# A change to a kernel

A Trainium2 kernel in raw Bass. Each change is traced through the code before it is run; then its result is given, and at the end why.

## The reference

~~~python
import numpy as np
import jax
import jax.numpy as jnp
def _softmax(x, axis=-1):
    return jax.nn.softmax(x, axis=axis)
def _gelu(x):
    return jax.nn.gelu(x, approximate=True)
def _silu(x):
    return jax.nn.silu(x)
def _sigmoid(x):
    return jax.nn.sigmoid(x)
def _layernorm(x, axis=-1, eps=1e-05):
    m = jnp.mean(x, axis=axis, keepdims=True)
    v = jnp.var(x, axis=axis, keepdims=True)
    return (x - m) / jnp.sqrt(v + eps)
def _scatter_add(tgt, idx, src, axis=0):
    return tgt.at[idx].add(src)
def _segment_sum(src, seg, n):
    return jax.ops.segment_sum(src, seg, n)
kernel_name = 'mk_adj_resnorm_d1_adj_r2_c579a3'
def setup_inputs(seed: int=0):
    np.random.seed(seed)
    _w = jnp.asarray
    def _rec_inputs():
        import jax
        import jax.numpy as jnp
        _gk = jax.random.key(seed)
        x = -0.0002928 + 1 * jax.random.normal(jax.random.fold_in(_gk, 1), (4096, 256), jnp.float32)
        _a = jax.random.bernoulli(jax.random.fold_in(_gk, 2), 0.00195312, (4096, 4096))
        _a = jnp.logical_or(_a, jnp.swapaxes(_a, -1, -2))
        _a = jnp.logical_or(_a, jnp.eye(4096, dtype=bool))
        _af = _a.astype(jnp.float32)
        _af = _af * jax.random.uniform(jax.random.fold_in(_gk, 3), (4096, 4096), jnp.float32, 0.05, 5.41998)
        adj = _af
        return (x, adj)
    x, adj = _rec_inputs()
    def _L0_gnn_setup():
        import jax, jax.numpy as jnp
        import numpy as np
        N = 4096
        D = 256
        EPS = 1e-12
        key = jax.random.key(seed)
        k1, k2 = jax.random.split(key)
        cur = jax.random.normal(k1, (N, D), dtype=jnp.float32)
        incidence_m = jax.random.normal(k2, (N, N), dtype=jnp.float32)
        return {'cur': cur, 'incidence_m': incidence_m}
    _L0_gnn_all = _L0_gnn_setup()
    _L0_gnn_in = {k: v for k, v in _L0_gnn_all.items() if k in ()}
    del _L0_gnn_all
    return {'x': x, 'adj': adj}
def reference(x, adj):
    import jax
    import jax.numpy as jnp
    def _L0_gnn_ref(cur, incidence_m):
        import jax, jax.numpy as jnp
        import numpy as np
        N = 4096
        D = 256
        EPS = 1e-12
        mask = incidence_m > 0
        head = jax.lax.stop_gradient(mask.astype(incidence_m.dtype))
        head = head / jnp.maximum(jnp.sqrt(jnp.sum(head * head, axis=-1, keepdims=True)), EPS)
        inc = incidence_m + head
        edge_fea = inc @ cur
        edge_degree = jnp.sum(inc, axis=-1, keepdims=True)
        return edge_fea / edge_degree
    x = _layernorm(x + _L0_gnn_ref(x, adj), axis=-1)
    return x
_drawn_inputs = setup_inputs
def setup_inputs(seed=0):
    import zlib
    import numpy as np
    out = dict(_drawn_inputs(seed))
    spreads = {}
    factors = {}
    for name, (base, spread) in spreads.items():
        noise = np.random.default_rng([zlib.crc32(name.encode()), seed]).standard_normal(out[name].shape)
        drawn = base * np.exp(spread * noise) if base else spread * noise
        out[name] = jnp.asarray(drawn.astype(out[name].dtype))
    for name, factor in factors.items():
        out[name] = (out[name] * factor).astype(out[name].dtype)
    return out
~~~

## The kernel

This version passes the check below.

~~~python
import concourse.bass as bass
from concourse import mybir
from contextlib import ExitStack
def gnn_resnorm_kernel(nc: bass.Bass, x: bass.AP, adj: bass.AP, out: bass.AP):
    fp32 = mybir.dt.float32
    bf16 = mybir.dt.bfloat16
    ALU = mybir.AluOpType
    ACT = mybir.ActivationFunctionType
    P = 128
    N, D = x.shape
    TILES = N // P
    SQ = 32
    G = P // SQ
    COLS = N // G
    B = COLS // SQ
    EPS = 1e-5
    SIGN_SCALE = 2.0 ** 60
    SIGN_BIAS = -2.0 ** -90
    SLOT = 16 * G
    adj_v = adj.rearrange("(t q r) (g c) -> t g r q c", q=G, r=SQ, g=G)
    x_v = x.rearrange("(g b j) d -> g j b d", g=G, j=SQ)
    x_rows = x.rearrange("(t p) d -> t p d", p=P)
    out_rows = out.rearrange("(t p) d -> t p d", p=P)
    ctx = ExitStack()
    with ctx:
        def sb(name, shape, dt):
            return ctx.enter_context(nc.sbuf_tensor(name, shape, dt))
        def pb(name, shape, dt):
            return ctx.enter_context(nc.psum_tensor(name, shape, dt))
        def sem(name):
            return ctx.enter_context(nc.semaphore(name))
        raw = sb("raw", [P, 2, G, COLS], fp32)
        inc = sb("inc", [P, G, COLS], fp32)
        incT = sb("incT", [P, 2, B, G, SQ], fp32)
        xk = sb("xk", [P, B, D], fp32)
        xres = sb("xres", [P, 2, D], fp32)
        sign_out = sb("sign_out", [P, 2, COLS], bf16)
        sign_sum = sb("sign_sum", [P, 2, G], fp32)
        count = sb("count", [P, 2, G], fp32)
        norm = sb("norm", [P, 2, G], fp32)
        deg_part = sb("deg_part", [P, 2, G], fp32)
        half = sb("half", [P, G], fp32)
        minus_half = sb("minus_half", [P, 1], fp32)
        sign_bias = sb("sign_bias", [P, 1], fp32)
        quad_sum = sb("quad_sum", [P, P], fp32)
        own_quarter = sb("own_quarter", [P, G], fp32)
        deg_pick = sb("deg_pick", [P, G], fp32)
        deg = sb("deg", [P, 1], fp32)
        rdeg = sb("rdeg", [P, 1], fp32)
        y = sb("y", [P, 2, D], fp32)
        stats = sb("stats", [P, 6], fp32)
        stats_seen = sb("stats_seen", [P, 1], fp32)
        mean_var = sb("mean_var", [P, 2, 2], fp32)
        var_eps = sb("var_eps", [P, 2], fp32)
        rstd = sb("rstd", [P, 2], fp32)
        result = sb("result", [P, 2, D], fp32)
        scaled = [pb(f"scaled{i}", [P, COLS], fp32) for i in range(2)]
        edge = [pb(f"edge{i}", [P, 512], fp32) for i in range(2)]
        count_ps = pb("count_ps", [P, 512], fp32)
        deg_ps = pb("deg_ps", [P, 512], fp32)
        raw_in = [[sem(f"raw_in{s}{q}") for q in range(G)] for s in range(2)]
        xk_in = sem("xk_in")
        xres_in = [sem(f"xres_in{s}") for s in range(2)]
        consts_ready = sem("consts_ready")
        const_step = sem("const_step")
        signs_ready = sem("signs_ready")
        count_summed = sem("count_summed")
        count_ready = sem("count_ready")
        norm_ready = sem("norm_ready")
        scaled_ready = sem("scaled_ready")
        inc_ready = sem("inc_ready")
        incT_ready = sem("incT_ready")
        edge_ready = sem("edge_ready")
        deg_summed = sem("deg_summed")
        dve_step = sem("dve_step")
        y_ready = sem("y_ready")
        var_ready = sem("var_ready")
        rstd_ready = sem("rstd_ready")
        result_ready = sem("result_ready")
        stored = [sem(f"stored{s}") for s in range(2)]
        block = ctx.enter_context(nc.Block())
        PAIRS = TILES // 2
        @block.sync
        def _(sp):
            def load_quarter(t, s, u, q, reuse):
                if reuse:
                    sp.wait_ge(inc_ready, G * t - 2 * G + q + 1)
                for g in range(G):
                    sp.dma_start(raw[SQ * g:SQ * (g + 1), s, q, :], adj_v[t, g, :, q, :]).then_inc(raw_in[s][q], 16)
            def load_residual(t, s, reuse):
                if reuse:
                    sp.wait_ge(y_ready, t - 1)
                sp.dma_start(xres[:, s, :], x_rows[t]).then_inc(xres_in[s], 16)
            def store(t, s):
                sp.wait_ge(result_ready, t + 1)
                sp.dma_start(out_rows[t], result[:, s, :]).then_inc(stored[s], 16)
            for s in range(2):
                for q in range(G):
                    load_quarter(s, s, 0, q, False)
                load_residual(s, s, False)
            with sp.Fori(1, PAIRS) as u:
                for s in range(2):
                    t = 2 * u + s
                    for q in range(G):
                        load_quarter(t, s, u, q, True)
                    store(t - 2, s)
                    load_residual(t, s, True)
            for s in range(2):
                store(TILES - 2 + s, s)
            for s in range(2):
                sp.wait_ge(stored[s], 16 * PAIRS)
        @block.scalar
        def _(act):
            act.wait_ge(consts_ready, 1)
            def sign_quarter(t, s, u, q, reuse):
                act.wait_ge(raw_in[s][q], (u + 1) * SLOT)
                if reuse or q >= 2:
                    act.wait_ge(signs_ready, G * t + q - 1)
                nc.scalar.activation(sign_out[:, q % 2, :], raw[:, s, q, :], ACT.Sign, scale=SIGN_SCALE,
                                     bias=sign_bias[:, 0:1], accum_out=sign_sum[:, s, q:q + 1]).then_inc(signs_ready, 1)
            def scale_quarter(t, s, q, reuse):
                if q == 0:
                    act.wait_ge(norm_ready, t + 1)
                if reuse or q >= 2:
                    act.wait_ge(inc_ready, G * t + q - 1)
                nc.scalar.mul(scaled[q % 2][:, :], raw[:, s, q, :], norm[:, s, q:q + 1]).then_inc(scaled_ready, 1)
            for g in range(G):
                act.dma_start(xk[SQ * g:SQ * (g + 1), :, :], x_v[g]).then_inc(xk_in, 16)
            for q in range(G):
                sign_quarter(0, 0, 0, q, False)
            def tile(t, s, u, u_next, reuse, more=True):
                for q in range(G):
                    scale_quarter(t, s, q, reuse)
                    if more:
                        sign_quarter(t + 1, 1 - s, u_next, q, True)
            tile(0, 0, 0, 0, False)
            tile(1, 1, 0, 1, True)
            with act.Fori(1, PAIRS - 1) as u:
                tile(2 * u, 0, u, u, True)
                tile(2 * u + 1, 1, u, u + 1, True)
            tile(TILES - 2, 0, PAIRS - 1, PAIRS - 1, True)
            tile(TILES - 1, 1, PAIRS - 1, PAIRS, True, more=False)
        @block.gpsimd
        def _(pool):
            nc.gpsimd.memset(quad_sum[:, :], 0.0).then_inc(const_step, 1)
            nc.gpsimd.memset(half[:, :], 0.5)
            nc.gpsimd.memset(minus_half[:, :], -0.5)
            nc.gpsimd.memset(sign_bias[:, :], SIGN_BIAS)
            nc.gpsimd.memset(own_quarter[:, :], 0.0).then_inc(const_step, 1)
            pool.wait_ge(const_step, 2)
            for g in range(G):
                v = quad_sum[:, :].rearrange("p (g j) -> p g j", g=G)
                nc.gpsimd.affine_select(out=v, in_=v, compare_op=ALU.not_equal, fill=0.5, base=-SQ * g,
                                        pattern=[[0, G], [-1, SQ]], channel_multiplier=1).then_inc(const_step, 1)
                pool.wait_ge(const_step, 3 + g)
            for g in range(G):
                last = nc.gpsimd.memset(own_quarter[SQ * g:SQ * (g + 1), g:g + 1], 2.0)
            last.then_inc(consts_ready, 1)
            def norm_of(t, s):
                pool.wait_ge(count_ready, t + 1)
                nc.gpsimd.tensor_tensor(norm[:, s, :], count[:, s, :], half[:, :], ALU.pow).then_inc(norm_ready, 1)
            def rstd_of(t, s):
                pool.wait_ge(var_ready, t + 1)
                nc.gpsimd.tensor_tensor(rstd[:, s:s + 1], var_eps[:, s:s + 1], minus_half[:, :],
                                        ALU.pow).then_inc(rstd_ready, 1)
            norm_of(0, 0)
            norm_of(1, 1)
            with pool.Fori(1, PAIRS) as u:
                for s in range(2):
                    t = 2 * u + s
                    rstd_of(t - 2, s)
                    norm_of(t, s)
            for s in range(2):
                rstd_of(TILES - 2 + s, s)
        @block.vector
        def _(dve):
            def count_of(t, s):
                dve.wait_ge(count_summed, t + 1)
                nc.vector.tensor_scalar(count[:, s, :], count_ps[:, 0:G], float(N // 2), 1.0,
                                        ALU.add, ALU.max).then_inc(count_ready, 1)
            def inc_quarter(t, s, q, reuse):
                if reuse:
                    dve.wait_ge(incT_ready, G * t - G + q + 1)
                dve.wait_ge(scaled_ready, G * t + q + 1)
                nc.vector.scalar_tensor_tensor(inc[:, q, :], raw[:, s, q, :], 0.0, scaled[q % 2][:, :],
                                               ALU.is_gt, ALU.add,
                                               accum_out=deg_part[:, s, q:q + 1]).then_inc(inc_ready, 1)
            def transpose_quarter(t, s, q, reuse):
                if reuse and q == 0:
                    dve.wait_ge(edge_ready, t - 1)
                dve.wait_ge(inc_ready, G * t + q + 1)
                nc.vector.transpose(incT[:, s, :, q, :],
                                    inc[:, q, :].rearrange("p (b j) -> p b j", j=SQ)).then_inc(incT_ready, 1)
            def residual(t, s, u):
                def step(ins, k):
                    ins.then_inc(dve_step, 1)
                    dve.wait_ge(dve_step, STEPS * t + k)
                dve.wait_ge(deg_summed, t + 1)
                step(nc.vector.scalar_tensor_tensor(deg_pick[:, :], deg_ps[:, 0:G], 1.0, own_quarter[:, :],
                                                    ALU.mult, ALU.mult, accum_out=deg[:, :]), 1)
                step(nc.vector.reciprocal(rdeg[:, :], deg[:, :]), 2)
                dve.wait_ge(xres_in[s], 16 * (u + 1))
                nc.vector.scalar_tensor_tensor(y[:, s, :], edge[s][:, 0:D], rdeg[:, :], xres[:, s, :],
                                               ALU.mult, ALU.add).then_inc(y_ready, 1)
                dve.wait_ge(y_ready, t + 1)
                step(nc.vector.bn_stats(stats[:, :], y[:, s, :]), 3)
                nc.vector.tensor_copy(stats_seen[:, :], stats[:, 0:1])
                step(nc.vector.bn_aggr(mean_var[:, s, :], stats[:, :]), 4)
                nc.vector.tensor_scalar(var_eps[:, s:s + 1], mean_var[:, s, 1:2], EPS, None,
                                        ALU.add).then_inc(var_ready, 1)
            def normalise(t, s, u, reuse):
                dve.wait_ge(rstd_ready, t + 1)
                if reuse:
                    dve.wait_ge(stored[s], 16 * u)
                nc.vector.tensor_scalar(result[:, s, :], y[:, s, :], mean_var[:, s, 0:1], rstd[:, s:s + 1],
                                        ALU.subtract, ALU.mult).then_inc(result_ready, 1)
            STEPS = 4
            count_of(0, 0)
            def tile(t, s, u, u_before, reuse, before=True, count_next=True, reuse_before=True, reuse_inc=True):
                inc_quarter(t, s, 0, reuse_inc)
                inc_quarter(t, s, 1, reuse_inc)
                transpose_quarter(t, s, 0, reuse)
                inc_quarter(t, s, 2, reuse_inc)
                transpose_quarter(t, s, 1, reuse)
                inc_quarter(t, s, 3, reuse_inc)
                if count_next:
                    count_of(t + 1, 1 - s)
                transpose_quarter(t, s, 2, reuse)
                transpose_quarter(t, s, 3, reuse)
                if before:
                    residual(t - 1, 1 - s, u_before)
                    normalise(t - 1, 1 - s, u_before, reuse_before)
            tile(0, 0, 0, 0, False, before=False, reuse_inc=False)
            tile(1, 1, 0, 0, False, reuse_before=False)
            tile(2, 0, 1, 0, True, reuse_before=False)
            tile(3, 1, 1, 1, True)
            with dve.Fori(2, PAIRS - 1) as u:
                tile(2 * u, 0, u, u - 1, True)
                tile(2 * u + 1, 1, u, u, True)
            tile(TILES - 2, 0, PAIRS - 1, PAIRS - 2, True)
            tile(TILES - 1, 1, PAIRS - 1, PAIRS - 1, True, count_next=False)
            residual(TILES - 1, 1, PAIRS - 1)
            normalise(TILES - 1, 1, PAIRS - 1, True)
        @block.tensor
        def _(pe):
            def sum_counts(t, s, reuse):
                pe.wait_ge(signs_ready, G * t + G)
                if reuse:
                    pe.wait_ge(count_ready, t)
                nc.tensor.matmul(count_ps[:, 0:G], quad_sum[:, :], sign_sum[:, s, :],
                                 start=True, stop=True).then_inc(count_summed, 1)
            def products(t, s, b0, b1, reuse=False):
                if b0 == 0:
                    pe.wait_ge(incT_ready, G * t + G)
                    if reuse:
                        pe.wait_ge(y_ready, t - 1)
                for b in range(b0, b1):
                    last = nc.tensor.matmul(edge[s][:, 0:D], incT[:, s, b, :, :].rearrange("p q j -> p (q j)"),
                                            xk[:, b, :], start=(b == 0), stop=(b == B - 1))
                if b1 == B:
                    last.then_inc(edge_ready, 1)
            def sum_degrees(t, s, reuse):
                if reuse:
                    pe.wait_ge(dve_step, 4 * t - 3)
                nc.tensor.matmul(deg_ps[:, 0:G], quad_sum[:, :], deg_part[:, s, :],
                                 start=True, stop=True).then_inc(deg_summed, 1)
            pe.wait_ge(consts_ready, 1)
            sum_counts(0, 0, False)
            sum_counts(1, 1, True)
            pe.wait_ge(xk_in, 16 * G)
            def tile(t, s, reuse, counts=True, first=False):
                products(t, s, 0, B // 2, reuse)
                if counts:
                    sum_counts(t + 2, s, True)
                products(t, s, B // 2, B)
                sum_degrees(t, s, not first)
            tile(0, 0, False, first=True)
            tile(1, 1, False)
            with pe.Fori(1, PAIRS - 1) as u:
                for s in range(2):
                    tile(2 * u + s, s, True)
            tile(TILES - 2, 0, True, counts=False)
            tile(TILES - 1, 1, True, counts=False)
_INS = ["x", "adj"]
def kernel(**inputs):
    import numpy as _np
    import concourse.bacc as _bacc
    from concourse import mybir as _mybir
    from concourse.bass_utils import run_bass_kernel_spmd as _run
    nc = _bacc.Bacc("TRN2", target_bir_lowering=False, num_devices=1)
    arrays, args = {}, []
    for name in _INS:
        a = _np.ascontiguousarray(inputs[name])
        arrays[f"in_{name}_dram"] = a
        args.append(nc.dram_tensor(f"in_{name}_dram", a.shape, _mybir.dt.from_np(a.dtype), kind="ExternalInput").ap())
    shape = inputs["x"].shape
    args.append(nc.dram_tensor("out_0_dram", shape, _mybir.dt.float32, kind="ExternalOutput").ap())
    gnn_resnorm_kernel(nc, *args)
    r = _run(nc, [arrays], core_ids=[0])
    return r.results[0]["out_0_dram"]
~~~

## The check

Each version is built for the chip and then run in the instruction-level simulator with its race detector on. The run must end, and the outputs must be finite and agree with the reference within bounds. A version can fail by a data race, a semaphore race, a deadlock, NaN or inf, wrong values, a read of memory that it has not written, or a refusal by the build. The simulator fills memory that was never written with NaN and refuses most reads of bytes that still belong to an earlier tile. The race detector takes semaphore waits and drains, with what follows from them, as order. Queue order serves between TensorE's matmuls and transposes, except in the row-tile case below; on another engine it does not order a compute instruction's write after an earlier compute instruction's read, whatever the distance. It also counts as data races, when nothing orders them, two engines on one PSUM bank and 32-partition quadrant, reads included; two matmuls from different row tiles of one tiling mode into one bank and quadrant; and two Pool instructions in which different Q7 cores both read or both write the same 16 partitions, the cores being counted from each operand's start partition. A wait on an engine's compute instruction covers its earlier compute instructions. Most reads of SBUF or PSUM bytes last written under another tensor's name are refused, padding included.

## Change 1, to the kernel above

~~~diff
--- before.py
+++ after.py
@@ -3,6 +3,7 @@
 from contextlib import ExitStack
 def gnn_resnorm_kernel(nc: bass.Bass, x: bass.AP, adj: bass.AP, out: bass.AP):
     fp32 = mybir.dt.float32
+    fp32r = mybir.dt.float32r
     bf16 = mybir.dt.bfloat16
     ALU = mybir.AluOpType
     ACT = mybir.ActivationFunctionType
@@ -31,10 +32,12 @@
             return ctx.enter_context(nc.semaphore(name))
         raw = sb("raw", [P, 2, G, COLS], fp32)
         inc = sb("inc", [P, G, COLS], fp32)
-        incT = sb("incT", [P, 2, B, G, SQ], fp32)
-        xk = sb("xk", [P, B, D], fp32)
+        incT = sb("incT", [P, G, B, SQ], fp32)
+        inc_hi = sb("inc_hi", [P, 2, B, G, SQ], fp32r)
+        inc_lo = sb("inc_lo", [P, 2, B, G, SQ], fp32r)
+        x_split = sb("x_split", [P, B, 2, D], fp32r)
         xres = sb("xres", [P, 2, D], fp32)
-        sign_out = sb("sign_out", [P, 2, COLS], bf16)
+        sign_out = sb("sign_out", [P, COLS], bf16)
         sign_sum = sb("sign_sum", [P, 2, G], fp32)
         count = sb("count", [P, 2, G], fp32)
         norm = sb("norm", [P, 2, G], fp32)
@@ -47,6 +50,7 @@
         deg_pick = sb("deg_pick", [P, G], fp32)
         deg = sb("deg", [P, 1], fp32)
         rdeg = sb("rdeg", [P, 1], fp32)
+        y_main = sb("y_main", [P, D], fp32)
         y = sb("y", [P, 2, D], fp32)
         stats = sb("stats", [P, 6], fp32)
         stats_seen = sb("stats_seen", [P, 1], fp32)
@@ -59,7 +63,9 @@
         count_ps = pb("count_ps", [P, 512], fp32)
         deg_ps = pb("deg_ps", [P, 512], fp32)
         raw_in = [[sem(f"raw_in{s}{q}") for q in range(G)] for s in range(2)]
-        xk_in = sem("xk_in")
+        x_in = [sem(f"x_in{i}") for i in range(2)]
+        x_hi_ready = sem("x_hi_ready")
+        x_lo_ready = sem("x_lo_ready")
         xres_in = [sem(f"xres_in{s}") for s in range(2)]
         consts_ready = sem("consts_ready")
         const_step = sem("const_step")
@@ -70,6 +76,9 @@
         scaled_ready = sem("scaled_ready")
         inc_ready = sem("inc_ready")
         incT_ready = sem("incT_ready")
+        hi_ready = sem("hi_ready")
+        hi_pool_ready = sem("hi_pool_ready")
+        lo_ready = sem("lo_ready")
         edge_ready = sem("edge_ready")
         deg_summed = sem("deg_summed")
         dve_step = sem("dve_step")
@@ -80,9 +89,17 @@
         stored = [sem(f"stored{s}") for s in range(2)]
         block = ctx.enter_context(nc.Block())
         PAIRS = TILES // 2
+        XB = B // 8
+        X_CHUNKS = B // XB
+        ACT_HI = 2
+        STEPS = 5
+        def x_stage(c):
+            return incT[:, 2 + c % 2, :, :].rearrange("p b j -> p (b j)").rearrange("p (b d) -> p b d", d=D)
+        def hi_of(s, q):
+            return inc_hi[:, s, :, q, :]
         @block.sync
         def _(sp):
-            def load_quarter(t, s, u, q, reuse):
+            def load_quarter(t, s, q, reuse):
                 if reuse:
                     sp.wait_ge(inc_ready, G * t - 2 * G + q + 1)
                 for g in range(G):
@@ -96,27 +113,38 @@
                 sp.dma_start(out_rows[t], result[:, s, :]).then_inc(stored[s], 16)
             for s in range(2):
                 for q in range(G):
-                    load_quarter(s, s, 0, q, False)
+                    load_quarter(s, s, q, False)
+            for s in range(2):
+                for q in range(G):
+                    load_quarter(2 + s, s, q, True)
                 load_residual(s, s, False)
-            with sp.Fori(1, PAIRS) as u:
+            with sp.Fori(2, PAIRS) as u:
                 for s in range(2):
                     t = 2 * u + s
                     for q in range(G):
-                        load_quarter(t, s, u, q, True)
-                    store(t - 2, s)
-                    load_residual(t, s, True)
+                        load_quarter(t, s, q, True)
+                    store(t - 4, s)
+                    load_residual(t - 2, s, True)
+            for s in range(2):
+                store(TILES - 4 + s, s)
+                load_residual(TILES - 2 + s, s, True)
             for s in range(2):
                 store(TILES - 2 + s, s)
             for s in range(2):
                 sp.wait_ge(stored[s], 16 * PAIRS)
         @block.scalar
         def _(act):
-            act.wait_ge(consts_ready, 1)
-            def sign_quarter(t, s, u, q, reuse):
+            for c in range(X_CHUNKS):
+                if c >= 2:
+                    act.wait_ge(x_lo_ready, c - 1)
+                for g in range(G):
+                    act.dma_start(x_stage(c)[SQ * g:SQ * (g + 1)],
+                                  x_v[g, :, XB * c:XB * (c + 1), :]).then_inc(x_in[c % 2], 16)
+            def sign_quarter(t, s, u, q, first=False):
                 act.wait_ge(raw_in[s][q], (u + 1) * SLOT)
-                if reuse or q >= 2:
-                    act.wait_ge(signs_ready, G * t + q - 1)
-                nc.scalar.activation(sign_out[:, q % 2, :], raw[:, s, q, :], ACT.Sign, scale=SIGN_SCALE,
+                if not first:
+                    act.wait_ge(signs_ready, G * t + q)
+                nc.scalar.activation(sign_out[:, :], raw[:, s, q, :], ACT.Sign, scale=SIGN_SCALE,
                                      bias=sign_bias[:, 0:1], accum_out=sign_sum[:, s, q:q + 1]).then_inc(signs_ready, 1)
             def scale_quarter(t, s, q, reuse):
                 if q == 0:
@@ -124,22 +152,31 @@
                 if reuse or q >= 2:
                     act.wait_ge(inc_ready, G * t + q - 1)
                 nc.scalar.mul(scaled[q % 2][:, :], raw[:, s, q, :], norm[:, s, q:q + 1]).then_inc(scaled_ready, 1)
-            for g in range(G):
-                act.dma_start(xk[SQ * g:SQ * (g + 1), :, :], x_v[g]).then_inc(xk_in, 16)
+            def round_quarter(t, s, q, reuse):
+                if reuse:
+                    act.wait_ge(edge_ready, t - 1)
+                act.wait_ge(incT_ready, G * t + q + 1)
+                nc.scalar.copy(hi_of(s, q), incT[:, q, :, :]).then_inc(hi_ready, 1)
+            act.wait_ge(consts_ready, 1)
             for q in range(G):
-                sign_quarter(0, 0, 0, q, False)
-            def tile(t, s, u, u_next, reuse, more=True):
-                for q in range(G):
-                    scale_quarter(t, s, q, reuse)
-                    if more:
-                        sign_quarter(t + 1, 1 - s, u_next, q, True)
-            tile(0, 0, 0, 0, False)
-            tile(1, 1, 0, 1, True)
+                sign_quarter(0, 0, 0, q, first=(q == 0))
+            def tile(t, s, u_next, reuse_scaled=True, reuse_hi=True, more=True):
+                order = ["t0", "s0", "t1", "s1", "s2", "t2", "s3", "h0", "t3", "h1"]
+                for step in order:
+                    q = int(step[1])
+                    if step[0] == "t":
+                        scale_quarter(t, s, q, reuse_scaled)
+                    elif step[0] == "h":
+                        round_quarter(t, s, q, reuse_hi)
+                    elif more:
+                        sign_quarter(t + 1, 1 - s, u_next, q)
+            tile(0, 0, 0, reuse_scaled=False, reuse_hi=False)
+            tile(1, 1, 1, reuse_hi=False)
             with act.Fori(1, PAIRS - 1) as u:
-                tile(2 * u, 0, u, u, True)
-                tile(2 * u + 1, 1, u, u + 1, True)
-            tile(TILES - 2, 0, PAIRS - 1, PAIRS - 1, True)
-            tile(TILES - 1, 1, PAIRS - 1, PAIRS, True, more=False)
+                tile(2 * u, 0, u)
+                tile(2 * u + 1, 1, u + 1)
+            tile(TILES - 2, 0, PAIRS - 1)
+            tile(TILES - 1, 1, PAIRS, more=False)
         @block.gpsimd
         def _(pool):
             nc.gpsimd.memset(quad_sum[:, :], 0.0).then_inc(const_step, 1)
@@ -163,17 +200,48 @@
                 pool.wait_ge(var_ready, t + 1)
                 nc.gpsimd.tensor_tensor(rstd[:, s:s + 1], var_eps[:, s:s + 1], minus_half[:, :],
                                         ALU.pow).then_inc(rstd_ready, 1)
+            def round_quarter(t, s, q, reuse):
+                if reuse:
+                    pool.wait_ge(edge_ready, t - 1)
+                pool.wait_ge(incT_ready, G * t + q + 1)
+                nc.gpsimd.tensor_scalar(hi_of(s, q), incT[:, q, :, :], 1.0, 1.0, ALU.mult, ALU.mult).then_inc(hi_pool_ready, 1)
+            def low_quarter(t, s, q):
+                if q < ACT_HI:
+                    pool.wait_ge(hi_ready, ACT_HI * t + q + 1)
+                else:
+                    pool.wait_ge(hi_pool_ready, (G - ACT_HI) * t + q - ACT_HI + 1)
+                nc.gpsimd.tensor_tensor(inc_lo[:, s, :, q, :], incT[:, q, :, :], hi_of(s, q).bitcast(fp32),
+                                        ALU.subtract).then_inc(lo_ready, 1)
             norm_of(0, 0)
-            norm_of(1, 1)
-            with pool.Fori(1, PAIRS) as u:
-                for s in range(2):
-                    t = 2 * u + s
+            def tile(t, s, reuse=True, more=True):
+                low_quarter(t, s, 0)
+                if reuse:
                     rstd_of(t - 2, s)
-                    norm_of(t, s)
+                low_quarter(t, s, 1)
+                round_quarter(t, s, 2, reuse)
+                if more:
+                    norm_of(t + 1, 1 - s)
+                low_quarter(t, s, 2)
+                round_quarter(t, s, 3, reuse)
+                low_quarter(t, s, 3)
+            tile(0, 0, reuse=False)
+            tile(1, 1, reuse=False)
+            with pool.Fori(1, PAIRS - 1) as u:
+                tile(2 * u, 0)
+                tile(2 * u + 1, 1)
+            tile(TILES - 2, 0)
+            tile(TILES - 1, 1, more=False)
             for s in range(2):
                 rstd_of(TILES - 2 + s, s)
         @block.vector
         def _(dve):
+            for c in range(X_CHUNKS):
+                dve.wait_ge(x_in[c % 2], SLOT * (c // 2 + 1))
+                hi = x_split[:, XB * c:XB * (c + 1), 0, :]
+                nc.vector.tensor_copy(hi, x_stage(c)).then_inc(x_hi_ready, 1)
+                dve.wait_ge(x_hi_ready, c + 1)
+                nc.vector.tensor_tensor(x_split[:, XB * c:XB * (c + 1), 1, :], x_stage(c), hi.bitcast(fp32),
+                                        ALU.subtract).then_inc(x_lo_ready, 1)
             def count_of(t, s):
                 dve.wait_ge(count_summed, t + 1)
                 nc.vector.tensor_scalar(count[:, s, :], count_ps[:, 0:G], float(N // 2), 1.0,
@@ -186,11 +254,12 @@
                                                ALU.is_gt, ALU.add,
                                                accum_out=deg_part[:, s, q:q + 1]).then_inc(inc_ready, 1)
             def transpose_quarter(t, s, q, reuse):
-                if reuse and q == 0:
-                    dve.wait_ge(edge_ready, t - 1)
+                if reuse:
+                    dve.wait_ge(lo_ready, G * t - G + q + 1)
+                elif q == 2:
+                    dve.wait_ge(x_lo_ready, X_CHUNKS)
                 dve.wait_ge(inc_ready, G * t + q + 1)
-                nc.vector.transpose(incT[:, s, :, q, :],
-                                    inc[:, q, :].rearrange("p (b j) -> p b j", j=SQ)).then_inc(incT_ready, 1)
+                nc.vector.transpose(incT[:, q, :, :].rearrange("p b j -> p (b j)"), inc[:, q, :]).then_inc(incT_ready, 1)
             def residual(t, s, u):
                 def step(ins, k):
                     ins.then_inc(dve_step, 1)
@@ -200,12 +269,14 @@
                                                     ALU.mult, ALU.mult, accum_out=deg[:, :]), 1)
                 step(nc.vector.reciprocal(rdeg[:, :], deg[:, :]), 2)
                 dve.wait_ge(xres_in[s], 16 * (u + 1))
-                nc.vector.scalar_tensor_tensor(y[:, s, :], edge[s][:, 0:D], rdeg[:, :], xres[:, s, :],
+                step(nc.vector.scalar_tensor_tensor(y_main[:, :], edge[s][:, D:2 * D], rdeg[:, :], xres[:, s, :],
+                                                    ALU.mult, ALU.add), 3)
+                nc.vector.scalar_tensor_tensor(y[:, s, :], edge[s][:, 0:D], rdeg[:, :], y_main[:, :],
                                                ALU.mult, ALU.add).then_inc(y_ready, 1)
                 dve.wait_ge(y_ready, t + 1)
-                step(nc.vector.bn_stats(stats[:, :], y[:, s, :]), 3)
+                step(nc.vector.bn_stats(stats[:, :], y[:, s, :]), 4)
                 nc.vector.tensor_copy(stats_seen[:, :], stats[:, 0:1])
-                step(nc.vector.bn_aggr(mean_var[:, s, :], stats[:, :]), 4)
+                step(nc.vector.bn_aggr(mean_var[:, s, :], stats[:, :]), 5)
                 nc.vector.tensor_scalar(var_eps[:, s:s + 1], mean_var[:, s, 1:2], EPS, None,
                                         ALU.add).then_inc(var_ready, 1)
             def normalise(t, s, u, reuse):
@@ -214,33 +285,34 @@
                     dve.wait_ge(stored[s], 16 * u)
                 nc.vector.tensor_scalar(result[:, s, :], y[:, s, :], mean_var[:, s, 0:1], rstd[:, s:s + 1],
                                         ALU.subtract, ALU.mult).then_inc(result_ready, 1)
-            STEPS = 4
             count_of(0, 0)
-            def tile(t, s, u, u_before, reuse, before=True, count_next=True, reuse_before=True, reuse_inc=True):
-                inc_quarter(t, s, 0, reuse_inc)
-                inc_quarter(t, s, 1, reuse_inc)
+            def tile(t, s, u_before, reuse=True, before=True, reuse_before=True, more=True):
+                inc_quarter(t, s, 0, reuse)
+                inc_quarter(t, s, 1, reuse)
                 transpose_quarter(t, s, 0, reuse)
-                inc_quarter(t, s, 2, reuse_inc)
+                inc_quarter(t, s, 2, reuse)
                 transpose_quarter(t, s, 1, reuse)
-                inc_quarter(t, s, 3, reuse_inc)
-                if count_next:
+                if before:
+                    residual(t - 2, s, u_before)
+                inc_quarter(t, s, 3, reuse)
+                transpose_quarter(t, s, 2, reuse)
+                if more:
                     count_of(t + 1, 1 - s)
-                transpose_quarter(t, s, 2, reuse)
                 transpose_quarter(t, s, 3, reuse)
                 if before:
-                    residual(t - 1, 1 - s, u_before)
-                    normalise(t - 1, 1 - s, u_before, reuse_before)
-            tile(0, 0, 0, 0, False, before=False, reuse_inc=False)
-            tile(1, 1, 0, 0, False, reuse_before=False)
-            tile(2, 0, 1, 0, True, reuse_before=False)
-            tile(3, 1, 1, 1, True)
+                    normalise(t - 2, s, u_before, reuse_before)
+            tile(0, 0, 0, reuse=False, before=False)
+            tile(1, 1, 0, before=False)
+            tile(2, 0, 0, reuse_before=False)
+            tile(3, 1, 0, reuse_before=False)
             with dve.Fori(2, PAIRS - 1) as u:
-                tile(2 * u, 0, u, u - 1, True)
-                tile(2 * u + 1, 1, u, u, True)
-            tile(TILES - 2, 0, PAIRS - 1, PAIRS - 2, True)
-            tile(TILES - 1, 1, PAIRS - 1, PAIRS - 1, True, count_next=False)
-            residual(TILES - 1, 1, PAIRS - 1)
-            normalise(TILES - 1, 1, PAIRS - 1, True)
+                tile(2 * u, 0, u - 1)
+                tile(2 * u + 1, 1, u - 1)
+            tile(TILES - 2, 0, PAIRS - 2)
+            tile(TILES - 1, 1, PAIRS - 2, more=False)
+            for s in range(2):
+                residual(TILES - 2 + s, s, PAIRS - 1)
+                normalise(TILES - 2 + s, s, PAIRS - 1, True)
         @block.tensor
         def _(pe):
             def sum_counts(t, s, reuse):
@@ -251,36 +323,39 @@
                                  start=True, stop=True).then_inc(count_summed, 1)
             def products(t, s, b0, b1, reuse=False):
                 if b0 == 0:
-                    pe.wait_ge(incT_ready, G * t + G)
+                    pe.wait_ge(lo_ready, G * t + G)
                     if reuse:
                         pe.wait_ge(y_ready, t - 1)
                 for b in range(b0, b1):
-                    last = nc.tensor.matmul(edge[s][:, 0:D], incT[:, s, b, :, :].rearrange("p q j -> p (q j)"),
-                                            xk[:, b, :], start=(b == 0), stop=(b == B - 1))
+                    nc.tensor.matmul(edge[s][:, :], inc_hi[:, s, b, :, :].rearrange("p q j -> p (q j)"),
+                                     x_split[:, b, :, :].rearrange("p h d -> p (h d)"), start=(b == 0), stop=False)
+                    last = nc.tensor.matmul(edge[s][:, D:2 * D], inc_lo[:, s, b, :, :].rearrange("p q j -> p (q j)"),
+                                            x_split[:, b, 0, :], start=False, stop=(b == B - 1))
                 if b1 == B:
                     last.then_inc(edge_ready, 1)
             def sum_degrees(t, s, reuse):
                 if reuse:
-                    pe.wait_ge(dve_step, 4 * t - 3)
+                    pe.wait_ge(dve_step, STEPS * t - STEPS + 1)
                 nc.tensor.matmul(deg_ps[:, 0:G], quad_sum[:, :], deg_part[:, s, :],
                                  start=True, stop=True).then_inc(deg_summed, 1)
             pe.wait_ge(consts_ready, 1)
             sum_counts(0, 0, False)
             sum_counts(1, 1, True)
-            pe.wait_ge(xk_in, 16 * G)
-            def tile(t, s, reuse, counts=True, first=False):
-                products(t, s, 0, B // 2, reuse)
+            pe.wait_ge(x_lo_ready, X_CHUNKS)
+            MID = B // 2
+            def tile(t, s, reuse=True, counts=True, first=False):
+                products(t, s, 0, MID, reuse)
                 if counts:
                     sum_counts(t + 2, s, True)
-                products(t, s, B // 2, B)
+                products(t, s, MID, B)
                 sum_degrees(t, s, not first)
-            tile(0, 0, False, first=True)
-            tile(1, 1, False)
+            tile(0, 0, reuse=False, first=True)
+            tile(1, 1, reuse=False)
             with pe.Fori(1, PAIRS - 1) as u:
                 for s in range(2):
-                    tile(2 * u + s, s, True)
-            tile(TILES - 2, 0, True, counts=False)
-            tile(TILES - 1, 1, True, counts=False)
+                    tile(2 * u + s, s)
+            tile(TILES - 2, 0, counts=False)
+            tile(TILES - 1, 1, counts=False)
 _INS = ["x", "adj"]
 def kernel(**inputs):
     import numpy as _np
~~~

### Trace

1. The hunks, in the diff's order:
   - dtype: adds `fp32r`.
   - Buffers: `incT` becomes single `[P, G, B, SQ]`. `inc_hi`, `inc_lo`, `x_split` (fp32r) and `y_main` are new, `xk` goes, `sign_out` becomes one slot.
   - Semaphores: `x_in[2]`, `x_hi_ready`, `x_lo_ready`, `hi_ready`, `hi_pool_ready`, `lo_ready`. `STEPS` becomes 5.
   - Sync: raw loads run further ahead; stores lag by 4, residual loads by 2.
   - Scalar: staged x loads, new sign order, `round_quarter` for q 0 and 1.
   - GpSimd: `round_quarter` for q 2 and 3, `low_quarter`, interleaved `rstd_of`/`norm_of`.
   - Vector: x split; the transpose waits on `lo_ready`, no longer on `edge_ready`; `residual(t - 2, s, ...)` moves between `inc_quarter` 2 and 3 of tile t.
   - Tensor: two fp32r matmuls per b, into `edge[s]` 0:512 and 256:512.

2. Space. TILES=32, G=4, COLS=1024, B=32, PAIRS=16. Per partition: raw 32 KiB, inc 16, incT 16, inc_hi 32, inc_lo 32, x_split 64, together 192 KiB. xres, sign_out, y and result add 2 KiB each, y_main 1 KiB, quad_sum 0.5 KiB, the rest well under 1 KiB. About 202 KiB against roughly 208 usable: it fits. PSUM stays at 4 + 2 + 1 + 1 = 8 banks.

3. x staging. `x_stage(c)` is quarter 2 or 3 of incT, 1024 floats seen as 4 x 256. Chunk c raises `x_in[c % 2]` by 4 x 16 = 64, and DVE waits `SLOT * (c // 2 + 1)`: 64 for c=0, 256 for c=7. Chunk c+2 is issued only after `x_lo_ready` reaches c+1, so two chunks never mix on one semaphore. In tile 0, `dve.wait_ge(x_lo_ready, X_CHUNKS)` stands before transpose q=2 reuses the stage. Closed.

4. The fp32r operands: every one is written under its own name and dtype before PE reads it, `x_split` by DVE, `inc_hi` by ACT and Pool, `inc_lo` by Pool. The moving operand is 512 wide and fills one bank. At b=0, `start=True` covers all 512 columns, and the second matmul adds onto 256:512 with `start=False`. Columns 0:256 hold hi·hi and 256:512 hold hi·lo + lo·hi, which `y_main` and `y` add. Values are sound.

5. Reuse of incT, inc_hi and inc_lo. `transpose_quarter(t, q)` waits `lo_ready` 4t-4+q+1, so the low pass of (t-1, q) has read incT, and that pass follows the hi pass of that quarter. Both rounders wait `edge_ready` t-1, which is the end of products(t-2); the low pass inherits that through `hi_ready` or `hi_pool_ready`. For t=2 the wait is 1, for t=31 it is 30. Closed.

6. Does the shifted pipeline deadlock? `sum_degrees(t)` waits `dve_step` 5t-4, the first step of residual(t-1), now in DVE tile t+1. To get there DVE needs inc(t+1, 0..2), hence norm(t+1) and `sum_counts(t+1)`, issued in PE tile t-1. In the middle of PE tile t, `sum_counts(t + 2, s, True)` needs signs from ACT tile t+1, where s3 follows t2 and needs only inc(t+1, 0). Pool's `rstd_of(t - 2, s)` needs residual(t-2), which needs `sum_degrees(t-2)`, gated by residual(t-3) in DVE tile t-1. SP at t=4 stores tile 0 and then loads residual 2, both behind earlier events. No cycle appears.

7. DVE's own write-after-read cases. Is `y[:, s, :]` of tile t ordered after normalise(t-2) read that slot? residual(t) waits `xres_in[s]`, and SP issues that load after `store(t-2)`, which waits `result_ready` t-1. This also covers `mean_var`, and through `var_ready` the `rstd` slot. `y_main` and `rdeg` are covered by `y_ready`. `stats` is covered by step 5. Closed.

8. `deg_part` has two slots. `inc_quarter(t, s, q)` writes `accum_out=deg_part[:, s, q:q + 1]`, and PE reads `deg_part[:, s, :]` in `sum_degrees(t-2)`. Which wait puts that read before the new write? DVE's wait for `sum_degrees(t-2)` is `dve.wait_ge(deg_summed, t + 1)` inside residual(t-2). The old code ran that residual in DVE tile t-1, before any inc of tile t. The new tile runs `inc_quarter` 0, 1 and 2 first and `residual(t - 2, s, u_before)` after them.

9. Testing t=2 for another path into `inc_quarter(2, 0, 0)`, which writes `deg_part[:, 0, 0]`:
   - Direct waits are `incT_ready` 5 (DVE's own transpose(1,0)) and `scaled_ready` 9.
   - `scaled_ready` 9 leads to ACT's wait on `norm_ready` 3, Pool's `count_ready` 3, DVE's `count_summed` 3, and so `sum_counts(2)`. In PE tile 0 that matmul comes after `products(0, 0, 0, MID)` and before the second half and `sum_degrees(0)`. A wait covers earlier PE instructions, not later ones.
   - DVE's last `lo_ready` wait in tile 1 is 4, for low(0,3). Pool tiles 0 and 1 and ACT tiles 0 and 1 have no `edge_ready` wait.
   - SP's loads of tile 2 wait on `inc_ready` 1 to 4, a DVE event.
   - DVE has no `deg_summed` wait yet, since tiles 0 and 1 have `before=False`.
   
   So nothing orders the read in `sum_degrees(0)` before DVE's write to `deg_part[:, 0, 0]`.

10. Later tiles. At t=10, the latest `deg_summed` wait before inc(10,0) is 8, from residual(7) in tile 9; it covers `sum_degrees(7)`. The read in question is `sum_degrees(8)`, count 9. Rounding in tile 9 waits `edge_ready` 8, products(7). Even `edge_ready` 9 would come before `sum_degrees(8)` in PE order. inc(10,1) and inc(10,2) gain nothing, as their scaled quarters depend on raw loads and `inc_ready`. Quarter 3 is safe, since residual(8) has waited. The exposure repeats at t=31 against `sum_degrees(29)`. The Trainium skill's overview calls engines independent processors and unsynchronised access to the same memory a real hazard.

11. Remaining slots. `sign_sum[:, 1 - s]` is rewritten after `norm_ready` t+1, which follows `sum_counts(t)` and therefore the older read. `norm[:, 1-s]` is rewritten after `sum_counts(t+1)`, which waits signs issued after the older scale. `edge[s]` is protected by `y_ready` t-1, `deg_ps` by `dve_step`, and the single `sign_out` by `signs_ready` 4t+q. `result` is protected by `stored[s]`. All close.

12. Weighing. Space, operands, arithmetic and progress hold. The one fault is the write of `deg_part[:, s, 0:3]` by DVE against PE's read two tiles earlier, caused by moving the residual after three incs. It exists from tile 2 on in the order relation, whatever the actual timing, so a detector that accepts only waits and drains, with what follows from them, as order between engines should report it. The timing may well leave the values right, so wrong numbers rank below. Forecast: a data race on `deg_part`.

Verdict before the run: it fails with a data race (chance of passing: 6 in 100).

### Result

The version failed with a data race.

~~~text
RaceCondition: Single-core race (core 0)
WRITE(deg_part) without proper synchronization with prior op READ(deg_part) which is PE instruction #68, but this WRITE is only synchronized with PE instructions through #35.
Prior Instruction I-1332 :  PE Matmult out=[dt.float32@deg_ps_set:[[512, 128], [1, 4]]] in=[dt.float32@deg_part_set:[[8, 128], [1, 4]], dt.float32@quad_sum_set:[[128, 128], [1, 128]]] start_tensor_calc=True stop_tensor_calc=True tile_size=(128, 128) tile_position=(0, 0)  update:S[deg_summed]++1
Current Instruction I-872 : DVE TensorScalarPtr wait:S[scaled_ready]>=9 out=[dt.float32@inc_set:[[4096, 128], [1, 1024]], dt.float32@deg_part_set:[[8, 128], [1, 1]]] in=[dt.float32@raw_set:[[8192, 128], [1, 1024]], 0, dt.float32@scaled0_set:[[1024, 128], [1, 1024]]] op0=AluOpType.is_gt reverse0=False op1=AluOpType.add reverse1=False apply_transpose=False is_tensor_scalar_addr=False is_scalar_tensor_tensor=True is_tensor_tensor_scan=False negate_second_output=False  update:S[inc_ready]++1
~~~

## Trying a fix

Steps 8 and 9 found it: PE #68 (2 + 64 + 1 + 1) is `sum_degrees(0)`, while `scaled_ready` 9 reaches only #35, `sum_counts(2)`. I-872 is `inc_quarter(2, 0, 0)`. DVE must wait `deg_summed` t - 1 before quarter 0, keeping the residual where the change put it.

~~~diff
--- before.py
+++ after.py
@@ -288,4 +288,6 @@
             count_of(0, 0)
             def tile(t, s, u_before, reuse=True, before=True, reuse_before=True, more=True):
+                if before:
+                    dve.wait_ge(deg_summed, t - 1)
                 inc_quarter(t, s, 0, reuse)
                 inc_quarter(t, s, 1, reuse)
~~~

The wait is 1 at tile 2 and 30 at tile 31, so it covers `sum_degrees(t - 2)` before any write to that `deg_part` slot. That matmul needs `residual(t - 3)`, `lo_ready` 4t - 4 and the signs of tile t, all reachable without DVE tile t, so no cycle appears. The next increment needs `residual(t - 2)`, after the wait. Other slots close on recount; a later fault hidden by the early stop is the remaining risk. Chance of passing: 90 in 100.

The patched version passed the check.

The run confirms that the patched version passes the check, with no race, deadlock or wrong value; it was not run on a chip. The wait cures the fault by a true order. It gives up the overlap of `inc_quarter` 0 to 2 of tile t with an unfinished `sum_degrees(t-2)`; the residual stays where the change put it. More `deg_part` slots are another place to mend, untried and with more indexing.

## Why change 1 failed

The deciding rule is the check's, applied in the message: only waits and drains, with what follows from them, order one engine against another, and a wait on an engine's compute instruction covers its earlier compute instructions, not its later ones. Before the change, `residual(t - 1, 1 - s, u_before)` stood after the incs in each DVE tile from tile 1 on. So the `deg_summed` wait of `residual(t - 2)`, in tile t-1, had already covered the older read of the slot before tile t wrote it.

A chip is exposed too: the Trainium skill's overview calls engines independent and unsynchronised access to the same memory a real hazard. Whether the write lands before the read on a chip is timing, not run.

The trace in hindsight. Steps 8 and 9 decided it, and both hold. The message settles the missing `deg_summed` order at tile 2; the exposure at tiles 10 and 31 follows from the code, but no run shows it. The patched version's pass supports the space, the fp32r operands and the absence of deadlock, and no second fault showed behind the first.

To carry over. When a software pipeline is deepened by moving a consumer block later, list every wait inside that block and ask which reused buffer its position protected. Here the `deg_summed` wait also guarded the reuse of `deg_part`.
